# Linear attention block with a top-two mixture-of-experts feed-forward layer

A Trainium2 kernel in raw Bass, and a series of changes to it. Each change is traced through the code, then its result is given.

The kernel runs in three phases over 8192 tokens. Phase one walks 16 groups of 512 tokens, normalises them, forms queries, keys and values with high/low split matmuls, and sums keys with values in `kv`. Phase two walks the same groups, forms attention outputs, routes each token to experts, and scatters token rows from the two `rows` buffers into `xs` by the indices in `dest`. Phase three walks 135 items of 128 rows; each item is loaded, turned, passed through gate, up and down products with weights from one of two halves of `wbuf`, and added into `out` by an accumulating DMA. Each engine has its own instruction stream, and counting semaphores order every buffer and PSUM bank between engines.

## The inputs

The reference program's inputs, by name, type and shape:

~~~text
L0_attn_x: float32 [2, 4096, 512]
L0_attn_w_qkv: float32 [1536, 512]
L0_attn_w_proj: float32 [512, 512]
L0_attn_b_proj: float32 [512]
L0_ffn_router_logits: float32 [512, 8]
L0_ffn_gating_einsum: float32 [8, 2, 512, 512]
L0_ffn_linear: float32 [8, 512, 512]
L0_ffn_per_expert_scale: float32 [8]
L0_ffn_router_scale: float32 [512]
L0_c: float32 [2, 512]
L0_wmod: float32 [512, 3072]
~~~

## The kernel

This version passes the check below. Parts that the changes do not touch are left out, as marked.

~~~python
from contextlib import ExitStack
import numpy as np
import concourse.bass as bass
from concourse import mybir
F32 = mybir.dt.float32
F32R = mybir.dt.float32r
BF16 = mybir.dt.bfloat16
I32 = mybir.dt.int32
U32 = mybir.dt.uint32
ALU = mybir.AluOpType
ACT = mybir.ActivationFunctionType
AX = mybir.AxisListType
P = 128
B, S, C = 2, 4096, 512
E, H = 8, 512
HEAD = 32
NT = B * S
FC = C // P
GT = 512
TPG = GT // P
NG = NT // GT
GPB = NG // B
HG = C // P
LN_EPS = 1e-5
DEN_EPS = 1e-15
RMS_EPS = 1e-6
VW = 132
EW = FC * 2 * H + (H // P) * C
DOWN = FC * 2 * H
QW = 1536
QPE = EW // QW
CAP = NT + P
ROW = 528
W_AT, TOK_AT = C, C + E
META = 12
ITEMS = (2 * NT + E * (P - 1)) // P
RING = 4
SCAT = 16 * 2 * TPG
PASSES = ((0, 0), (0, 1), (1, 0))
def at_least(eng, sem, value):
    if isinstance(value, int) and value <= 0:
        return
    eng.wait_ge(sem, value)
class Steps:
    def __init__(self, eng, sem, each):
        self.eng, self.sem, self.each = eng, sem, each
    def begin(self, turn):
        self.base, self.n = turn * self.each, 0
    def did(self, ins):
        self.n += 1
        ins.then_inc(self.sem, 1)
    def settle(self, wait=at_least):
        wait(self.eng, self.sem, self.base + self.n)
    def end(self):
        assert self.n == self.each, (self.n, self.each)
def build(nc, x, c_t, wmod, wqkv, wproj, b_proj, r_w, r_scale, pes, moe_w, out):
    qd = nc.dram_tensor("q_split", (NG * 2 * P, FC * GT), F32, kind="Internal").ap()
    wd = nc.dram_tensor("expert_split", (E * QPE * P, 2 * QW), F32, kind="Internal").ap()
    mod_d = nc.dram_tensor("mod_rows", (B, 6 * C), F32, kind="Internal").ap()
    xs = nc.dram_tensor("expert_rows", (E * CAP + P, ROW), F32, kind="Internal").ap()
    keep, ph1, ph2, ph3 = ExitStack(), ExitStack(), ExitStack(), ExitStack()
    def sb(stack, name, shape, dt, side=None):
        return stack.enter_context(nc.sbuf_tensor(name, shape, dt, side=side) if side else nc.sbuf_tensor(name, shape, dt))
    def sem(name):
        return keep.enter_context(nc.semaphore(name))
    bank = [keep.enter_context(nc.psum_tensor(f"bank{i}", [P, 512], F32)) for i in range(8)]
# ... lines 67 to 72 left out
    lane = sb(keep, "lane", [P, 1], F32)
    item_no = sb(keep, "item_no", [P, ITEMS], F32)
    modcol = sb(keep, "modcol", [P, 2 * FC * B], F32)
    modbc = sb(keep, "modbc", [P, B, 4, C], F32)
# ... lines 77 to 83 left out
    tok_no = sb(keep, "tok_no", [P, TPG], F32)
    tables = sb(keep, "tables", [P, 2, ITEMS], I32)
    wq = [sb(ph1, f"wq_{k}", [P, FC, 3 * C], F32R) for k in ("hi", "lo")]
    raw = sb(ph1, "raw", [P, 2, QW], F32)
# ... lines 88 to 120 left out
    lnt = sb(ph2, "lnt", [P, C], F32)
    rows = [sb(ph2, f"rows{i}", [P, TPG, ROW], F32) for i in range(2)]
    h2t = sb(ph2, "h2t", [P, TPG, C], F32)
    sq_out = sb(ph2, "sq_out", [P, C], F32)
# ... lines 125 to 141 left out
    ntli = sb(ph2, "ntli", [P, E], I32)
    it_e, it_r, it_t = (sb(ph2, f"it_{i}", [P, ITEMS], F32) for i in range(3))
    ph2.close()
    wbuf = sb(ph3, "wbuf", [P, 2 * 2 * EW], F32R)
# ... lines 146 to 158 left out
    def f32(ap):
        return ap.bitcast(F32)
    T_B, Q_B, K_B, V_B, KV_B = bank[0:2], bank[2:4], bank[4], bank[5], bank[6:8]
    Y_B, D_B, N_B, R_B = bank[0:2], bank[2:4], bank[4:6], bank[6]
    XT_B, HT_B, G_B, U_B, O_B = bank[0], bank[1], bank[2], bank[3], bank[4]
# ... lines 164 to 184 left out
    s_r1, s_r2, s_mk, s_rank, s_ranku = sem("route_step"), sem("place_step"), sem("mask_ready"), sem("rank_done"), sem("rank_taken")
    s_rowm, s_free, s_dest, s_scat = sem("row_numbers"), sem("rows_free"), sem("dest_ready"), sem("rows_scattered")
    s_it, s_pad, s_padi = sem("item_step"), sem("pads_scattered"), sem("pad_rows_ready")
    s_w, s_xr, s_xt, s_xthi, s_xtlo, s_meta = sem("weights_loaded"), sem("rows_loaded"), sem("x_turned"), sem("x_hi_ready"), sem("x_lo_ready"), sem("meta_kept")
    s_g, s_u, s_ga, s_h, s_ht, s_hthi, s_htlo = sem("gate_done"), sem("up_done"), sem("gelu_ready"), sem("act_ready"), sem("act_turned"), sem("act_hi_ready"), sem("act_lo_ready")
    s_o, s_cur, s_gb0, s_gbr, s_or, s_add = sem("down_done"), sem("cur_ready"), sem("gb0_ready"), sem("gb_rows_step"), sem("out_rows_ready"), sem("rows_added")
    def wait_apart(eng, sem, value):
        at_least(eng, sem, value)
        if not isinstance(value, int):
            eng.sem_inc(s_passed, 1)
    def group_rows(t, g):
        return t[bass.ds(g * GT, GT), :].rearrange("(t p) c -> p t c", p=P)
    def batch_of(g):
        return g // GPB if isinstance(g, int) else (g >> 3) & 1
    assert GPB == 8
    def phase1_over(eng):
        eng.wait_ge(s_kv, 2 * NG)
        eng.wait_ge(s_qst, 32 * NG)
        eng.wait_ge(s_wst, 32 * E * QPE)
        eng.wait_ge(s_wga, 8)
# ... lines 205 to 209 left out
    ITEM_STEPS = 42
    block = keep.enter_context(nc.Block())
    @block.sync
    def _(sp):
        sp.dma_start(c_sb[:, :], c_t).then_inc(s_c, 16)
        sp.dma_start(xg[:, :, :], group_rows(x, 0)).then_inc(s_x, 16)
        def load_wmod(m):
            at_least(sp, s_modpe, m - 1)
            sp.dma_start(mod_stage[m % 2][:, :, :], wmod[:, m * C:(m + 1) * C].rearrange("(f p) n -> p f n", p=P)).then_inc(s_mod[m % 2], 16)
        def load_raw(turn, half, src):
            at_least(sp, s_lo, 2 * turn + half - 1)
            sp.dma_start(raw[:, half, :], src).then_inc(s_raw[half], 16)
# ... lines 222 to 234 left out
        def load_expert_raw(g, s):
            load_raw(FC // 2 + g, s, moe_w[bass.ds((2 * g + s) * P, P), :])
        def store_expert(g, s):
            sp.wait_ge(s_lo, FC + 2 * g + s + 1)
            for k in range(2):
                sp.dma_start(wd[bass.ds((2 * g + s) * P, P), k * QW:(k + 1) * QW], f32(sp_hl[k][:, :])).then_inc(s_wst, 16)
        for s in range(2):
            load_expert_raw(0, s)
        def group1(g, last=False):
            if not last:
                sp.wait_ge(s_T, TPG * (g + 1))
                sp.dma_start(xg[:, :, :], group_rows(x, g + 1)).then_inc(s_x, 16)
            store_expert(g, 0)
            if not last:
                load_expert_raw(g + 1, 0)
            sp.wait_ge(s_qlo, g + 1)
            for k in range(2):
                sp.dma_start(qd[bass.ds((2 * g + k) * P, P), :], f32(q_hl[k][:, :, :]).rearrange("p f t -> p (f t)")).then_inc(s_qst, 16)
            store_expert(g, 1)
            if not last:
                load_expert_raw(g + 1, 1)
        group1(0)
        with sp.Fori(1, NG - 1) as g:
            group1(g)
        group1(NG - 1, last=True)
        phase1_over(sp)
        def load_q(g):
            for k in range(2):
                sp.dma_start(f32(q2[k][:, :, :]).rearrange("p f t -> p (f t)"), qd[bass.ds((2 * g + k) * P, P), :]).then_inc(s_q2, 16)
        def load_x(g):
            sp.dma_start(xb[:, :, :], group_rows(x, g)).then_inc(s_x2, 16)
# ... lines 266 to 268 left out
        sp.dma_start(out[NT:NT + P, :], padrow[:, 0:C]).then_inc(s_zst, 16)
        def group2(g, last=False):
            if not last:
                sp.wait_ge(s_num, HG * (g + 1))
                load_q(g + 1)
            sp.wait_ge(s_x1, TPG * (g + 1))
            sp.dma_start(group_rows(out, g), x1[:, :, :]).then_inc(s_x1st, 16)
            if not last:
                load_x(g + 1)
        group2(0)
        with sp.Fori(1, NG - 1) as g:
            group2(g)
        group2(NG - 1, last=True)
        phase2_over(sp)
        def load_weights(e, half):
            for q in range(QPE):
                sp.dma_start(f32(wbuf[:, bass.ds(half * 2 * EW + q * 2 * QW, 2 * QW)]),
                             wd[bass.ds((e * QPE + q) * P, P), :]).then_inc(s_w, 16)
        def load_rows(i):
            r = sp.value_load(tables[0:1, 0, bass.ds(i, 1)], min_val=0, max_val=E * CAP)
            sp.dma_start(xrow[:, :], xs[bass.ds(r, P), :]).then_inc(s_xr, 16)
        def next_weights(i):
            e = sp.value_load(tables[0:1, 1, bass.ds(i, 1)], min_val=0, max_val=E - 1)
            e_before = sp.value_load(tables[0:1, 1, bass.ds(i - 1, 1)], min_val=0, max_val=E - 1)
            with sp.If(e > e_before):
                with sp.If(e < E - 1):
                    wait_apart(sp, s_w, 16 * QPE * (e + 1))
                    wait_apart(sp, s_o, i)
                    nxt = sp.value_load(tables[0:1, 1, bass.ds(i, 1)], min_val=0, max_val=E - 2) + 1
                    load_weights(nxt, nxt & 1)
        def item(i):
            sp.wait_ge(s_xt, i)
            wait_apart(sp, s_meta, i)
            load_rows(i)
        load_rows(0)
        for e in range(2):
            at_least(sp, s_w, 16 * QPE * e)
            load_weights(e, e)
        item(1)
        item(2)
        with sp.Fori(3, ITEMS) as i:
            next_weights(i - 2)
            item(i)
        next_weights(ITEMS - 2)
        sp.wait_ge(s_add, 16 * ITEMS)
    @block.gpsimd
    def _(pool):
        pool.memset(ident[:, :], 0.0).then_inc(s_id, 1)
        pool.memset(before[:, :], 1.0).then_inc(s_id, 1)
        pool.memset(ones[:, :], 1.0).then_inc(s_id, 1)
        pool.memset(headmask[:, :], 1.0).then_inc(s_id, 1)
        pool.wait_ge(s_id, 4)
        pool.affine_select(out=ident[:, :], in_=ident[:, :], compare_op=ALU.not_equal, fill=1.0, base=0,
                           pattern=[[-1, P]], channel_multiplier=1).then_inc(s_id, 1)
        pool.affine_select(out=before[:, :], in_=before[:, :], compare_op=ALU.is_gt, fill=0.0, base=0,
                           pattern=[[1, P]], channel_multiplier=-1).then_inc(s_id, 1)
        blocks = headmask[:, :].rearrange("p (a n) -> p a n", n=HEAD)
        pool.affine_select(out=blocks, in_=blocks, compare_op=ALU.is_ge, fill=0.0, base=0,
                           pattern=[[-HEAD, P // HEAD], [0, HEAD]], channel_multiplier=1).then_inc(s_id, 1)
        pool.wait_ge(s_id, 7)
        pool.affine_select(out=blocks, in_=blocks, compare_op=ALU.is_ge, fill=0.0, base=HEAD - 1,
                           pattern=[[HEAD, P // HEAD], [0, HEAD]], channel_multiplier=-1).then_inc(s_id, 1)
        pool.iota(iota_e[:, :], [[1, E]], base=0, channel_multiplier=0, allow_small_or_imprecise_dtypes=True).then_inc(s_id, 1)
        pool.iota(lane[:, :], [[1, 1]], base=0, channel_multiplier=1, allow_small_or_imprecise_dtypes=True).then_inc(s_id, 1)
        pool.iota(list_at[:, :], [[CAP, E]], base=0, channel_multiplier=0, allow_small_or_imprecise_dtypes=True).then_inc(s_id, 1)
        pool.iota(next_row[:, :], [[CAP, E]], base=0, channel_multiplier=0, allow_small_or_imprecise_dtypes=True).then_inc(s_id, 1)
        pool.iota(item_no[:, :], [[1, ITEMS]], base=0, channel_multiplier=0, allow_small_or_imprecise_dtypes=True).then_inc(s_id, 1)
        pool.iota(tok_no[:, :], [[P, TPG]], base=0, channel_multiplier=1, allow_small_or_imprecise_dtypes=True).then_inc(s_id, 1)
        def group1(g):
            pool.wait_ge(s_qhi, g + 1)
            at_least(pool, s_qst, 32 * g)
            pool.tensor_tensor(q_hl[1][:, :, :], qf[:, :, :], f32(q_hl[0][:, :, :]), ALU.subtract).then_inc(s_qlo, 1)
        group1(0)
        pool.wait_ge(s_modbc, 16 * B)
        pool.wait_ge(s_const, 16 * 5)
        for b in range(B):
            at_least(pool, s_wga, 4 * b)
            for f in range(FC):
                last = pool.tensor_tensor(mod_odd[:, f, :], wproj_f[:, f, :], modbc[:, b, 0, :], ALU.mult)
            last.then_inc(s_wga, 1)
            pool.wait_ge(s_wga, 4 * b + 1)
            pool.tensor_copy(wp[0][:, b, :, :], mod_odd[:, :, :]).then_inc(s_wga, 1)
            pool.wait_ge(s_wga, 4 * b + 2)
            pool.tensor_tensor(wp[1][:, b, :, :], mod_odd[:, :, :], f32(wp[0][:, b, :, :]), ALU.subtract).then_inc(s_wga, 1)
            pool.tensor_tensor(modbc[:, b, 0, :], modbc[:, b, 0, :], bproj[:, :], ALU.mult).then_inc(s_wga, 1)
        with pool.Fori(1, NG) as g:
            group1(g)
        phase1_over(pool)
        pool.memset(rows[0][:, :, C:], 0.0).then_inc(s_free, 1)
        pool.memset(rows[1][:, :, C:], 0.0)
        pool.memset(padrow[:, :], 0.0).then_inc(s_padi, 1)
        pool.wait_ge(s_padi, 1)
        pool.tensor_scalar(padrow[:, TOK_AT:TOK_AT + 1].bitcast(I32), lane[:, :], float(NT), None, ALU.add).then_inc(s_padi, 1)
        def add_bias(g):
            pool.wait_ge(s_x2, 16 * (g + 1))
            for t in range(TPG):
                pool.tensor_tensor(xb[:, t, :], xb[:, t, :], modbc[:, batch_of(g), 0, :] if isinstance(g, int) else
                                   modbc[:, bass.ds(batch_of(g), 1), 0, :].rearrange("p a n -> p (a n)"), ALU.add).then_inc(s_xb, 1)
        def low_on(g):
            for j in range(HG):
                pool.wait_ge(s_onhi, HG * g + j + 1)
                pool.tensor_tensor(on[1][:, j, :], onf[j % 2][:, :], f32(on[0][:, j, :]), ALU.subtract).then_inc(s_onlo, 1)
        def number_rows(g, par):
            if not isinstance(g, int) or g:
                wait_apart(pool, s_rowm, 2 * g)
            pool.tensor_copy(rows[par][:, :, TOK_AT].bitcast(I32), tok_no[:, :]).then_inc(s_rowm, 1)
            wait_apart(pool, s_rowm, 2 * g + 1)
            pool.tensor_scalar(tok_no[:, :], tok_no[:, :], float(GT), None, ALU.add).then_inc(s_rowm, 1)
        def scatter(g, par):
            pool.wait_ge(s_scat, SCAT * g)
            pool.sem_inc(s_free, 1)
            pool.wait_ge(s_dest, g + 1)
            wait_apart(pool, s_rowm, 2 * g + 1)
            for t in range(TPG):
                for k in range(2):
                    pool.indirect_dma_start(out=xs, out_offset=bass.IndirectOffsetOnAxis(dest[par][:, k, t:t + 1], 0),
                                            in_=rows[par][:, t, :], in_offset=None).then_inc(s_scat, 16)
        def group2(g, par, last=False, first=False):
            if not first:
                scatter(g - 1, 1 - par)
            number_rows(g, par)
            if not last:
                low_on(g + 1)
                add_bias(g + 1)
        low_on(0)
        add_bias(0)
        group2(0, 0, first=True)
        group2(1, 1)
        group2(2, 0)
        with pool.Fori(1, (NG - 2) // 2) as j:
            group2(2 * j + 1, 1)
            group2(2 * j + 2, 0)
        group2(NG - 1, 1, last=True)
        scatter(NG - 1, 1)
        pool.wait_ge(s_padi, 3)
        pool.wait_ge(s_scat, SCAT * NG)
        for e in range(E + 1):
            pool.indirect_dma_start(out=xs, out_offset=bass.IndirectOffsetOnAxis(pad_to[:, e:e + 1], 0),
                                    in_=padrow[:, :], in_offset=None).then_inc(s_pad, 16)
        phase2_over(pool)
        def item(i):
            pool.wait_ge(s_or, i + 1)
            wait_apart(pool, s_add, 16 * i)
            pool.indirect_dma_start(out=out, out_offset=bass.IndirectOffsetOnAxis(cur_tok[:, 0:1], 0), in_=orow[:, :],
                                    in_offset=None, compute_op=ALU.add).then_inc(s_add, 16)
        item(0)
        with pool.Fori(1, ITEMS) as i:
            item(i)
        pool.wait_ge(s_add, 16 * ITEMS)
    @block.scalar
    def _(act):
        act.preload_act_table_set("natural_log_exp_and_others")
        act.wait_ge(s_c, 16)
        act.activation(c_exp[:, :], c_sb[:, :], ACT.Exp, scale=-1.0).then_inc(s_cexp, 1)
        def split_hi(turn, half, dst, settled=None):
            act.wait_ge(s_raw[half], 16 * (turn + 1))
            if settled is not None:
                at_least(act, s_wst, settled)
            act.activation(dst, raw[:, half, :], ACT.Copy).then_inc(s_hi, 1)
        aln = Steps(act, s_aln, 1)
        def seed1(g):
            aln.begin(g)
            act.wait_ge(s_var, g + 1)
            aln.did(act.activation(lnv[:, :], ve[:, :], ACT.Ln))
            aln.settle()
            act.activation(y0[:, :], lnv[:, :], ACT.Exp, scale=-0.5).then_inc(s_seed, 1)
            aln.end()
        def hi1(g, t):
            act.wait_ge(s_hf, TPG * g + t + 1)
            act.activation(h_t[0][:, :, t * P:(t + 1) * P], hf[t % 2][:, :, :], ACT.Copy).then_inc(s_hhi, 1)
        seed1(0)
        for f in range(FC):
            split_hi(f // 2, f % 2, wq[0][:, f, :])
            hi1(0, f)
        act.wait_ge(s_modrow, 6)
        act.dma_start(mod_d.rearrange("b (m n) -> b m n", m=6), mod_row[:, :, :]).then_inc(s_modst, 16)
        act.wait_ge(s_modst, 16)
        act.wait_ge(s_col, 1)
        for b in range(B):
            act.dma_start(modbc[:, b, :, :].rearrange("p m n -> p (m n)"), mod_d[b, 2 * C:6 * C].partition_broadcast(P)).then_inc(s_modbc, 16)
        def group1(g, last=False):
            if not last:
                seed1(g + 1)
            for j in range(FC):
                act.wait_ge(s_q, FC * g + j + 1)
                if j == 0:
                    at_least(act, s_qlo, g)
                act.activation(qf[:, j, :], Q_B[j % 2][:, :], ACT.Relu).then_inc(s_qe, 1)
            at_least(act, s_qst, 32 * g)
            act.wait_ge(s_qe, FC * (g + 1))
            act.activation(q_hl[0][:, :, :], qf[:, :, :], ACT.Copy).then_inc(s_qhi, 1)
            split_hi(FC // 2 + g, 0, sp_hl[0][:, :], 32 * 2 * g)
            for t in range(TPG):
                act.wait_ge(s_k, TPG * g + t + 1)
                at_least(act, s_vk, TPG * g + t - 1)
                act.activation(k_sb[t % 2][:, :], K_B[:, :], ACT.Relu).then_inc(s_ke, 1)
                if not last:
                    hi1(g + 1, t)
                if t == 1:
                    split_hi(FC // 2 + g, 1, sp_hl[0][:, :], 32 * (2 * g + 1))
        group1(0)
        with act.Fori(1, NG - 1) as g:
            group1(g)
        group1(NG - 1, last=True)
# ... lines 473 to 490 left out
        def square(g, t, par):
            act.wait_ge(s_h2, TPG * g + t + 1)
            at_least(act, s_sq, TPG * g + t)
            if t == 0:
                at_least(act, s_var3, g)
            act.activation(sq_out[:, :], rows[par][:, t, 0:C], ACT.Square, accum_out=ss[:, t:t + 1]).then_inc(s_sq, 1)
        def group2(g, par, last=False):
            seed2(g, 0)
            square(g, 0, par)
            square(g, 1, par)
            seed2(g, 1)
            if last:
                square(g, 2, par)
                square(g, 3, par)
            else:
                den(g + 1, 0)
                den(g + 1, 1)
                on_hi(g + 1, 0)
                square(g, 2, par)
                on_hi(g + 1, 1)
                den(g + 1, 2)
                square(g, 3, par)
                den(g + 1, 3)
                on_hi(g + 1, 2)
                on_hi(g + 1, 3)
            for t in range(TPG):
                act.wait_ge(s_h2t, TPG * g + t + 1)
                at_least(act, s_lg, TPG * g)
                act.activation(h2t[:, t, :], Y_B[t % 2][:, :], ACT.Copy).then_inc(s_h2te, 1)
            aln3.begin(g)
            act.wait_ge(s_var3, g + 1)
            aln3.did(act.activation(ln3[:, :], ve3[:, :], ACT.Ln))
            aln3.settle()
            act.activation(y3[:, :], ln3[:, :], ACT.Exp, scale=-0.5).then_inc(s_seed3, 1)
            aln3.end()
            act.wait_ge(s_dl, g + 1)
            act.activation(ex[:, :, :], dl[:, :, :], ACT.Exp).then_inc(s_ex, 1)
        den(0, 0)
        den(0, 1)
        on_hi(0, 0)
        on_hi(0, 1)
        den(0, 2)
        den(0, 3)
        on_hi(0, 2)
        on_hi(0, 3)
        group2(0, 0)
        with act.Fori(0, (NG - 2) // 2) as j:
            group2(2 * j + 1, 1)
            group2(2 * j + 2, 0)
        group2(NG - 1, 1, last=True)
        phase2_over(act)
        act.preload_act_table(ACT.Gelu_apprx_tanh)
        def x_hi(i):
            act.wait_ge(s_xt, i + 1)
            at_least(act, s_u, i)
            act.activation(x_t[0][:, :], XT_B[:, :], ACT.Copy).then_inc(s_xthi, 1)
        def gelu(i):
            act.wait_ge(s_g, i + 1)
            at_least(act, s_h, i)
            act.activation(gact[:, :], G_B[:, :], ACT.Gelu_apprx_tanh).then_inc(s_ga, 1)
        def act_hi(i):
            act.wait_ge(s_ht, i + 1)
            at_least(act, s_o, i)
            act.activation(act_t[0][:, :], HT_B[:, :], ACT.Copy).then_inc(s_hthi, 1)
        def gb_rows(i):
            act.wait_ge(s_cur, 2 * (i + 1))
            act.activation(gb0[:, :], modbc[:, 0, 3, :], ACT.Copy, scale=in_b0[:, 0:1]).then_inc(s_gb0, 1)
        x_hi(0)
        gelu(0)
        x_hi(1)
        def item(i, last=False):
            gelu(i)
            act_hi(i - 1)
            if not last:
                x_hi(i + 1)
            gb_rows(i - 1)
        item(1)
        with act.Fori(2, ITEMS - 1) as i:
            item(i)
        item(ITEMS - 1, last=True)
        act_hi(ITEMS - 1)
        gb_rows(ITEMS - 1)
    @block.vector
    def _(dve):
        tt, ts, stt = dve.tensor_tensor, dve.tensor_scalar, dve.scalar_tensor_tensor
        dve.memset(kv[:, :, :, :], 0.0).then_inc(s_kv, NG)
        for i in range(2):
            dve.memset(v_sb[i][:, :, P:], 1.0).then_inc(s_vset, 1)
        setup = Steps(dve, s_vset, 0)
        setup.begin(0)
        setup.n = 2
        dve.wait_ge(s_c, 16)
        dve.wait_ge(s_cexp, 1)
        setup.did(ts(c_exp[:, :], c_exp[:, :], 1.0, None, ALU.add))
        setup.settle()
        setup.did(dve.reciprocal(c_exp[:, :], c_exp[:, :]))
        setup.settle()
        tt(silu_c[:, :], c_sb[:, :], c_exp[:, :], ALU.mult).then_inc(s_silu, 1)
        lns = Steps(dve, s_ln, 2 * TPG + 4)
        def stats1(g):
            lns.begin(g)
            dve.wait_ge(s_x, 16 * (g + 1))
            for t in range(TPG):
                lns.did(dve.bn_stats(st[:, t, :], xg[:, t, :]))
            lns.settle(wait_apart)
            for t in range(TPG):
                lns.did(dve.bn_aggr(mv[:, t, :], st[:, t, :]))
            lns.settle()
            ts(ve[:, :], mv[:, :, 1], LN_EPS, None, ALU.add).then_inc(s_var, 1)
            dve.wait_ge(s_seed, g + 1)
            newton(lns, y0[:, :], ve[:, :], nt1[:, :], nt2[:, :], None)
            for t in range(TPG):
                ts(xg[:, t, :], xg[:, t, :], mv[:, t, 0:1], nt2[:, t:t + 1], ALU.subtract, ALU.mult).then_inc(s_z, 1)
            lns.end()
        def newton(steps, y, v, a, res, factor):
            steps.did(tt(a, y, y, ALU.mult))
            steps.settle()
            steps.did(tt(a, a, v, ALU.mult))
            steps.settle()
            steps.did(ts(a, a, -0.5, 1.5, ALU.mult, ALU.add))
            steps.settle()
            if factor is None:
                steps.did(tt(res, y, a, ALU.mult))
            else:
                steps.did(stt(res, y, factor, a, ALU.mult, ALU.mult))
            steps.settle()
        def turn1(g, t):
            dve.wait_ge(s_T, TPG * g + t + 1)
# ... lines 619 to 657 left out
        def group1(g, last=False):
            if not last:
                stats1(g + 1)
            split_lo(FC // 2 + g, 0, sp_hl[0][:, :], sp_hl[1][:, :])
            for t in range(TPG):
                dve.wait_ge(s_v, TPG * g + t + 1)
                at_least(dve, s_vk, TPG * g + t - 1)
                dve.tensor_copy(v_sb[t % 2][:, :, 0:P], V_B[:, :].rearrange("p (a n) -> p a n", a=HG)).then_inc(s_ve, 1)
                if not last:
                    turn1(g + 1, t)
                if t == 1:
                    split_lo(FC // 2 + g, 1, sp_hl[0][:, :], sp_hl[1][:, :])
            dve.wait_ge(s_vk, TPG * (g + 1))
            dve.wait_ge(s_kv, NG + g)
            for a in range(2):
                b = batch_of(g)
                acc = (kv[:, b, 2 * a:2 * a + 2, 0:P + 1] if isinstance(b, int) else
                       kv[:, bass.ds(b, 1), 2 * a:2 * a + 2, 0:P + 1].rearrange("p b a n -> p (b a) n"))
                last_add = tt(acc, acc, KV_B[a][:, 0:2 * VW].rearrange("p (a n) -> p a n", a=2)[:, :, 0:P + 1], ALU.add)
            last_add.then_inc(s_kv, 1)
        group1(0)
        with dve.Fori(1, NG - 1) as g:
            group1(g)
        group1(NG - 1, last=True)
# ... lines 682 to 724 left out
        def norm2(g, t, par):
            dve.wait_ge(s_free, g + 1)
            b = batch_of(g)
            def bc(k):
                return modbc[:, b, k, :] if isinstance(b, int) else modbc[:, bass.ds(b, 1), k, :].rearrange("p a n -> p (a n)")
# ... lines 730 to 732 left out
            l2.settle()
            stt(rows[par][:, t, 0:C], lnt[:, :], rstd2[:, t:t + 1], bc(1), ALU.mult, ALU.add).then_inc(s_h2, 1)
        r1 = Steps(dve, s_r1, 4 + 1 + 2 * TPG + 4 + 10)
        r2 = Steps(dve, s_r2, 4)
        def per_row(ap):
            return ap.unsqueeze(2).to_broadcast([P, TPG, E])
        def per_expert(ap):
            return ap.unsqueeze(1).to_broadcast([P, TPG, E])
        def route(g, par):
# ... lines 742 to 781 left out
            r1.settle()
            dve.wait_ge(s_free, g + 1)
            r1.did(tt(rows[par][:, :, W_AT:W_AT + E], wts[:, :, :], per_expert(pes_bc[:, :]), ALU.mult))
            r1.end()
        def place(g, par):
# ... lines 787 to 794 left out
            r2.did(dve.tensor_reduce(destf[:, :, :], chosen[:, :, :, :], AX.X, ALU.add))
            dve.wait_ge(s_free, g + 1)
            dve.wait_ge(s_r1, r1.each * (g + 1))
            r2.settle()
            dve.tensor_copy(dest[par][:, :, :], destf[:, :, :]).then_inc(s_dest, 1)
            r2.end()
        def group2(g, par, last=False, first=False):
            l2.begin(g)
            residual(g, 0)
            if not first:
                place(g - 1, 1 - par)
            residual(g, 1)
            rstd2_of(g, 0)
            norm2(g, 0, par)
            norm2(g, 1, par)
            residual(g, 2)
            residual(g, 3)
            rstd2_of(g, 1)
            if not last:
                divide(g + 1, 0)
            norm2(g, 2, par)
            if not last:
                divide(g + 1, 1)
            norm2(g, 3, par)
            if not last:
                divide(g + 1, 2)
                divide(g + 1, 3)
            l2.end()
            route(g, par)
        for j in range(HG):
            divide(0, j)
        group2(0, 0, first=True)
        with dve.Fori(0, (NG - 2) // 2) as j:
            group2(2 * j + 1, 1)
            group2(2 * j + 2, 0)
        group2(NG - 1, 1, last=True)
        place(NG - 1, 1)
        its = Steps(dve, s_it, ITEM_STEPS)
        its.begin(0)
        def step(ins):
            its.did(ins)
            its.settle()
# ... lines 837 to 859 left out
        step(dve.tensor_copy(tables[:, 1, :], it_e[:, :]))
        its.end()
        phase2_over(dve)
        def x_lo(i):
            dve.wait_ge(s_xthi, i + 1)
            at_least(dve, s_u, i)
            tt(x_t[1][:, :], XT_B[:, :], f32(x_t[0][:, :]), ALU.subtract).then_inc(s_xtlo, 1)
        def keep_meta(i):
            dve.wait_ge(s_xr, 16 * (i + 1))
            dve.tensor_copy(meta[:, bass.ds((i % RING if isinstance(i, int) else i & (RING - 1)) * META, META)],
                            xrow[:, W_AT:W_AT + META]).then_inc(s_meta, 1)
        def glu(i):
            dve.wait_ge(s_u, i + 1)
            dve.wait_ge(s_ga, i + 1)
            at_least(dve, s_ht, i)
            tt(hact[:, :], U_B[:, :], gact[:, :], ALU.mult).then_inc(s_h, 1)
        def act_lo(i):
            dve.wait_ge(s_hthi, i + 1)
            tt(act_t[1][:, :], HT_B[:, :], f32(act_t[0][:, :]), ALU.subtract).then_inc(s_htlo, 1)
        gbs = Steps(dve, s_gbr, 3)
        def out_rows(i):
            gbs.begin(i)
            at = (i % RING if isinstance(i, int) else i & (RING - 1)) * META
            e = dve.value_load(tables[0:1, 1, bass.ds(i, 1)], min_val=0, max_val=E - 1)
            at_least(dve, s_add, 16 * i)
            dve.wait_ge(s_meta, i + 1)
            gbs.did(dve.tensor_copy(cur_w[:, :], meta[:, bass.ds(at + e, 1)]))
            gbs.did(dve.tensor_copy(cur_tok[:, :], meta[:, bass.ds(at + E, 1)].bitcast(U32)))
            gbs.settle()
            ts(in_b0[:, :], cur_tok[:, :], float(S), None, ALU.is_lt).then_inc(s_cur, 1)
            ts(in_b1[:, :], cur_tok[:, :], float(S), None, ALU.is_ge).then_inc(s_cur, 1)
            dve.wait_ge(s_cur, 2 * (i + 1))
            dve.wait_ge(s_gb0, i + 1)
            gbs.did(stt(gbr[:, :], modbc[:, 1, 3, :], in_b1[:, 0:1], gb0[:, :], ALU.mult, ALU.add))
            dve.wait_ge(s_o, i + 1)
            gbs.settle()
            stt(orow[:, :], O_B[:, :], cur_w[:, 0:1], gbr[:, :], ALU.mult, ALU.mult).then_inc(s_or, 1)
            gbs.end()
        keep_meta(0)
        x_lo(0)
        glu(0)
        keep_meta(1)
        x_lo(1)
        def item(i, last=False):
            act_lo(i - 1)
            glu(i)
            if not last:
                keep_meta(i + 1)
                x_lo(i + 1)
            out_rows(i - 1)
        item(1)
        with dve.Fori(2, ITEMS - 1) as i:
            item(i)
        item(ITEMS - 1, last=True)
        act_lo(ITEMS - 1)
        out_rows(ITEMS - 1)
    @block.tensor
    def _(pe):
        mm = pe.matmul
        pe.wait_ge(s_silu, 1)
        for m in range(6):
            pe.wait_ge(s_mod[m % 2], 16 * (m // 2 + 1))
            at_least(pe, s_modrow, m - 1)
            for f in range(FC):
                last = mm(Q_B[m % 2][0:B, :], silu_c[:, f * B:(f + 1) * B], mod_stage[m % 2][:, f, :], start=(f == 0), stop=(f == FC - 1))
            last.then_inc(s_modpe, 1)
            if m == 1:
                pe.wait_ge(s_id, 6)
                pe.wait_ge(s_modrow, 2)
                for r in range(2 * FC):
                    last = pe.transpose(K_B[:, r * B:(r + 1) * B], mod_row[:, r // FC, r % FC * P:(r % FC + 1) * P], ident[0:B, 0:B])
                last.then_inc(s_colpe, 1)
                def turn(g, t):
                    pe.wait_ge(s_z, TPG * g + t + 1)
                    at_least(pe, s_hf, TPG * g + t - 1)
                    for f in range(FC):
                        last = pe.transpose(T_B[t % 2][:, f * P:(f + 1) * P], xg[:, t, f * P:(f + 1) * P], ident[:, :])
                    last.then_inc(s_T, 1)
                for t in range(TPG):
                    turn(0, t)
        def product(dst, parts, n, stationary, moving):
            k = 0
            for f in range(n):
                for a, b in PASSES[:parts]:
                    last = mm(dst, stationary(a, f), moving(b, f), start=(k == 0), stop=(k == parts * n - 1))
                    k += 1
            return last
        def kv_sums(g, t):
            pe.wait_ge(s_ke, TPG * g + t + 1)
            pe.wait_ge(s_ve, TPG * g + t + 1)
            if t == 0:
                pe.wait_ge(s_kv, NG + g)
            for a in range(HG):
                last = mm(KV_B[a // 2][:, a % 2 * VW:a % 2 * VW + P + 1], k_sb[t % 2][:, a * P:(a + 1) * P], v_sb[t % 2][:, a, 0:P + 1],
                          start=(t == 0 and a % 2 == 0), stop=(t == TPG - 1), skip_group_check=True)
            last.then_inc(s_vk, 1)
        def group1(g, last=False):
            pe.wait_ge(s_hlo, TPG * (g + 1))
            for j in range(FC):
                at_least(pe, s_qe, FC * g + j - 1)
                product(Q_B[j % 2][:, :], 3, FC, lambda a, f: wq[a][:, f, j * P:(j + 1) * P],
                        lambda b, f: h_t[b][:, f, :]).then_inc(s_q, 1)
            for t in range(TPG):
                at_least(pe, s_ke, TPG * g + t)
                product(K_B[:, :], 3, FC, lambda a, f: h_t[a][:, f, t * P:(t + 1) * P],
                        lambda b, f: wq[b][:, f, C:2 * C]).then_inc(s_k, 1)
                at_least(pe, s_ve, TPG * g + t)
                product(V_B[:, :], 3, FC, lambda a, f: h_t[a][:, f, t * P:(t + 1) * P],
                        lambda b, f: wq[b][:, f, 2 * C:3 * C]).then_inc(s_v, 1)
                if not last:
                    turn(g + 1, t)
                if t:
                    kv_sums(g, t - 1)
            kv_sums(g, TPG - 1)
        pe.wait_ge(s_lo, FC)
        pe.wait_ge(s_modrow, 6)
        group1(0)
        with pe.Fori(1, NG - 1) as g:
            group1(g)
        group1(NG - 1, last=True)
# ... lines 980 to 988 left out
        def rank(g):
# ... lines 990 to 997 left out
            last.then_inc(s_rank, 1)
        def group2(g, par, b_next, first=False):
            b = batch_of(g)
            pe.wait_ge(s_onlo, HG * (g + 1))
            for t in range(TPG):
                at_least(pe, s_x1, TPG * g + t - 1)
                if t == 0:
                    at_least(pe, s_h2te, TPG * g)
                product(Y_B[t % 2][:, :], 3, FC, lambda a, f: on[a][:, f, t * P:(t + 1) * P],
                        lambda k, f: wp[k][:, b, f, :] if isinstance(b, int) else
                        wp[k][:, bass.ds(b, 1), f, :].rearrange("p a n -> p (a n)")).then_inc(s_y, 1)
                if t == 0 and not first:
                    rank(g - 1)
            if b_next is not None:
                attend(g + 1, b_next)
            pe.wait_ge(s_x1, TPG * (g + 1))
            at_least(pe, s_ranku, g)
            def logits(t):
                pe.wait_ge(s_h2te, TPG * g + t + 1)
                for f in range(FC):
                    last = mm(R_B[:, t * E:(t + 1) * E], h2t[:, t, f * P:(f + 1) * P], rw[:, f, :], start=(f == 0), stop=(f == FC - 1))
                last.then_inc(s_lg, 1)
            for t in range(TPG):
                pe.wait_ge(s_h2, TPG * g + t + 1)
                at_least(pe, s_h2te, TPG * g + t - 1)
                for f in range(FC):
                    last = pe.transpose(Y_B[t % 2][:, f * P:(f + 1) * P], rows[par][:, t, f * P:(f + 1) * P], ident[:, :])
                last.then_inc(s_h2t, 1)
                if t:
                    logits(t - 1)
            logits(TPG - 1)
        attend(0, 0)
        group2(0, 0, 0, first=True)
        with pe.Fori(0, (GPB - 2) // 2) as j:
            group2(2 * j + 1, 1, 0)
            group2(2 * j + 2, 0, 0)
        with pe.Fori((GPB - 2) // 2, (NG - 2) // 2) as j:
            group2(2 * j + 1, 1, 1)
            group2(2 * j + 2, 0, 1)
        group2(NG - 1, 1, None)
        rank(NG - 1)
        phase2_over(pe)
        def expert_of(i):
            return pe.value_load(tables[0:1, 1, bass.ds(i, 1)], min_val=0, max_val=E - 1)
        def weights(e, at):
            base = pe.snap((e & 1) * (2 * EW), min_val=0, max_val=2 * EW)
            return lambda k, f: wbuf[:, bass.ds(base + (at(f) // QW * 2 * QW + k * QW + at(f) % QW), 512)]
        def turn_rows(i):
            pe.wait_ge(s_xr, 16 * (i + 1))
            at_least(pe, s_xtlo, i)
            for f in range(FC):
                last = pe.transpose(XT_B[:, f * P:(f + 1) * P], xrow[:, f * P:(f + 1) * P], ident[:, :])
            last.then_inc(s_xt, 1)
        def gate(i, e):
            pe.wait_ge(s_xtlo, i + 1)
            pe.wait_ge(s_w, 16 * QPE * (e + 1))
            at_least(pe, s_ga, i)
            product(G_B[:, :], 3, FC, lambda a, f: x_t[a][:, f * P:(f + 1) * P], weights(e, lambda f: f * 2 * H)).then_inc(s_g, 1)
        def up(i, e):
            at_least(pe, s_h, i)
            product(U_B[:, :], 3, FC, lambda a, f: x_t[a][:, f * P:(f + 1) * P], weights(e, lambda f: f * 2 * H + H)).then_inc(s_u, 1)
        def turn_act(i):
            pe.wait_ge(s_h, i + 1)
            at_least(pe, s_htlo, i)
            for f in range(H // P):
                last = pe.transpose(HT_B[:, f * P:(f + 1) * P], hact[:, f * P:(f + 1) * P], ident[:, :])
            last.then_inc(s_ht, 1)
        def down(i, e):
            pe.wait_ge(s_htlo, i + 1)
            at_least(pe, s_or, i)
            product(O_B[:, :], 3, H // P, lambda a, f: act_t[a][:, f * P:(f + 1) * P], weights(e, lambda f: DOWN + f * C)).then_inc(s_o, 1)
        turn_rows(0)
        e = expert_of(0)
        gate(0, e)
        up(0, e)
        turn_rows(1)
        def item(i, last=False):
            e, e_before = expert_of(i), expert_of(i - 1)
            gate(i, e)
            turn_act(i - 1)
            up(i, e)
            if not last:
                turn_rows(i + 1)
            down(i - 1, e_before)
        item(1)
        with pe.Fori(2, ITEMS - 1) as i:
            item(i)
        item(ITEMS - 1, last=True)
        turn_act(ITEMS - 1)
        down(ITEMS - 1, expert_of(ITEMS - 1))
    ph3.close()
    keep.close()
def laid_out(i):
    def chunks(a):
        return np.ascontiguousarray(a.reshape(-1, P, a.shape[1]).transpose(1, 0, 2).reshape(P, -1))
    gate = i["L0_ffn_gating_einsum"].transpose(0, 3, 1, 2).reshape(E, C, 2 * H)
    experts = np.stack([np.concatenate([chunks(gate[e]), chunks(i["L0_ffn_linear"][e])], axis=1) for e in range(E)])
    experts = np.ascontiguousarray(experts.reshape(E, P, QPE, QW).transpose(0, 2, 1, 3).reshape(E * QPE * P, QW))
    return {
        "x": np.ascontiguousarray(i["L0_attn_x"].reshape(NT, C)),
        "c_t": chunks(i["L0_c"].T),
        "wmod": np.ascontiguousarray(i["L0_wmod"]),
        "wqkv": chunks(i["L0_attn_w_qkv"].T),
        "wproj": chunks(i["L0_attn_w_proj"].T),
        "b_proj": np.ascontiguousarray(i["L0_attn_b_proj"]),
        "r_w": chunks(i["L0_ffn_router_logits"]),
        "r_scale": chunks(i["L0_ffn_router_scale"].reshape(C, 1)),
        "pes": np.ascontiguousarray(i["L0_ffn_per_expert_scale"]),
        "moe_w": experts,
    }
def kernel(**inputs):
    from concourse import bacc
    from concourse.bass_utils import run_bass_kernel_spmd
    nc = bacc.Bacc("TRN2", target_bir_lowering=False, num_devices=1)
    arrays = laid_out({k: np.asarray(v) for k, v in inputs.items()})
    aps = {n: nc.dram_tensor(f"in_{n}", a.shape, F32, kind="ExternalInput").ap() for n, a in arrays.items()}
    out = nc.dram_tensor("out_rows", (NT + P, C), F32, kind="ExternalOutput").ap()
    build(nc, out=out, **aps)
    got = run_bass_kernel_spmd(nc, [{f"in_{n}": a for n, a in arrays.items()}], core_ids=[0])
    return got.results[0]["out_rows"][:NT].reshape(B, S, C)
~~~

## The check

Each version is built for the chip and then run in the instruction-level simulator with its race detector on. The run must end, and the outputs must be finite and agree with the reference within bounds. A version can fail by a data race (a PSUM bank conflict among them), a semaphore race, a deadlock, NaN or inf, wrong values, a read of memory that it has not written, or a refusal by the build. The simulator fills memory that was never written with NaN and refuses most reads of bytes that still belong to an earlier tile.

## Change 1, to the kernel above

~~~diff
--- before.py
+++ after.py
@@ -393,9 +393,7 @@
         low_on(0)
         add_bias(0)
         group2(0, 0, first=True)
-        group2(1, 1)
-        group2(2, 0)
-        with pool.Fori(1, (NG - 2) // 2) as j:
+        with pool.Fori(0, (NG - 2) // 2) as j:
             group2(2 * j + 1, 1)
             group2(2 * j + 2, 0)
         group2(NG - 1, 1, last=True)
~~~

Pool's second-phase loop now starts at j = 0 and takes in groups 1 and 2, which were written out before it. Two things are to be checked: whether `scatter(g - 1, 1 - par)`, with register waits that begin at zero on `s_scat`, still orders `dest[0]` and `rows[0]` in the first turn, and whether `number_rows` writes `rows[1]` and steps `tok_no` in the right order there.

In turn j = 0, `group2(2 * j + 1, 1)` calls `scatter(0, 0)`. Its `pool.wait_ge(s_scat, SCAT * g)` asks for 0, and no scatter has been issued before it. `s_free` goes from the memset's 1 to 2. The scatters then wait for `s_dest` >= 1, raised by the copy into `dest[0]` in `place(0, 0)`, and for `s_rowm` >= 1, raised by group 0's token-number copy.

Later in that turn `scatter(1, 1)` waits for `s_scat` >= 128, all 8 × 16 increments of `scatter(0, 0)`, before it raises `s_free` to 3. `norm2`, `route` and `place` of group 2 wait for 3 before they write `rows[0]` or `dest[0]`. The reuse is ordered.

`number_rows(0, 0)` leaves `s_rowm` at 2. With g = 1 in a register the first wait asks for 2, so `tok_no` has been stepped. The copy into `rows[1]` makes 3, the second wait asks for 3, and the add of 512 follows. No scatter has read `rows[1]` yet. The 7 turns cover groups 1 to 14.

Verdict: it passes the check.

Result: the version passed the check.

## Change 2, to the kernel above

~~~diff
--- before.py
+++ after.py
@@ -354,8 +354,8 @@
         with pool.Fori(1, NG) as g:
             group1(g)
         phase1_over(pool)
-        pool.memset(rows[0][:, :, C:], 0.0).then_inc(s_free, 1)
-        pool.memset(rows[1][:, :, C:], 0.0)
+        for i in range(2):
+            pool.memset(rows[i][:, :, C:], 0.0).then_inc(s_scat, SCAT)
         pool.memset(padrow[:, :], 0.0).then_inc(s_padi, 1)
         pool.wait_ge(s_padi, 1)
         pool.tensor_scalar(padrow[:, TOK_AT:TOK_AT + 1].bitcast(I32), lane[:, :], float(NT), None, ALU.add).then_inc(s_padi, 1)
@@ -370,7 +370,8 @@
                 pool.tensor_tensor(on[1][:, j, :], onf[j % 2][:, :], f32(on[0][:, j, :]), ALU.subtract).then_inc(s_onlo, 1)
         def number_rows(g, par):
             if not isinstance(g, int) or g:
-                wait_apart(pool, s_rowm, 2 * g)
+                pool.wait_ge(s_rowm, 2 * g)
+            wait_apart(pool, s_scat, SCAT * (g + 1))
             pool.tensor_copy(rows[par][:, :, TOK_AT].bitcast(I32), tok_no[:, :]).then_inc(s_rowm, 1)
             wait_apart(pool, s_rowm, 2 * g + 1)
             pool.tensor_scalar(tok_no[:, :], tok_no[:, :], float(GT), None, ALU.add).then_inc(s_rowm, 1)
~~~

Both row-tail memsets now add `SCAT` to `s_scat`, the first no longer increments `s_free`, and `number_rows` also waits on `s_scat`. Two things are to be checked: whether `s_free` reaches `g + 1` for `norm2(g)` without depending on anything that waits for `norm2(g)`, and whether every wait on `s_scat` covers the scatters that must have finished reading `rows`.

The printed increment of `s_free` that remains is `pool.sem_inc(s_free, 1)` in `scatter`. Pool first reaches it in `group2(1, 1)`, behind `group2(0, 0, first=True)`, which runs `low_on(1)`. On the vector engine `norm2` of group 0 starts with `dve.wait_ge(s_free, g + 1)`: it needs 1 and finds 0, so `s_h2` stays at 0. On the scalar engine `square(g, 0, par)` needs `s_h2` >= 1 and stands before `on_hi(g + 1, 0)`.

The calls `on_hi(0, 0)` to `on_hi(0, 3)` match the counts 1 to 4 that `low_on(0)` takes from `s_onhi`. `low_on(1)` needs 5, so Pool stops in front of `scatter(0, 0)`. The circle of Pool, vector and scalar engines is closed.

The memsets put 256 into `s_scat`, so the wait of `scatter(1, 1)`, asking for 128, is met without group 0's scatters. `number_rows(2, 0)` asks for 384, and the Trainium skill ("DMA: Bandwidth & Descriptors") warns that increments of DMAs in flight together mix. That second fault on `rows[0]` lies behind the stop in group 0.

Verdict: it deadlocks.

Result: the version deadlocked.

~~~text
DeadlockException: Deadlock detected!
simulate(): machine quiescent with 41 timeline(s) still parked — deadlock:
  core 0 I-1271: parked on DeviceAcquire { device: Engine { engine: Activation, component: WAIT_STAGE }, role: OTHER, parts: DeviceParts { mask: 65535, mode: 0 } }
  core 0 I-1271: parked on SemWait { wait: SyncWait { sync_type: semaphore, id: 162, ant_name: Some("h2_ready"), wait_mode: sem_ge_imm, wait_value: Some(1), wait_reg: None }, receive_overhead_ns: 8 }
  core 0 I-1273: parked on DeviceAcquire { device: Engine { engine: Activation, component: WAIT_STAGE }, role: OTHER, parts: DeviceParts { mask: 65535, mode: 0 } }
  core 0 I-206: parked on SemWait { wait: SyncWait { sync_type: semaphore, id: 157, ant_name: Some("x1_ready"), wait_mode: sem_ge_imm, wait_value: Some(4), wait_reg: None }, receive_overhead_ns: 0 }
[cut]
~~~

## Change 3, to the kernel above

~~~diff
--- before.py
+++ after.py
@@ -564,8 +564,7 @@
             if not last:
                 x_hi(i + 1)
             gb_rows(i - 1)
-        item(1)
-        with act.Fori(2, ITEMS - 1) as i:
+        with act.Fori(1, ITEMS - 1) as i:
             item(i)
         item(ITEMS - 1, last=True)
         act_hi(ITEMS - 1)
~~~

The scalar engine's expert loop now starts at item 1, which was written out before it. Two things are to be checked: whether `act_hi(i - 1)` and `gb_rows(i - 1)`, with register wait values at i = 1, still wait for the producers and readers of item 0, and whether `x_hi(i + 1)` in that turn rewrites `x_t[0]` only after `up` has read it.

Before the loop the scalar engine runs `x_hi(0)`, `gelu(0)` and `x_hi(1)`. In the turn i = 1, `act_hi(i - 1)` waits for `s_ht` >= 1, raised by the last transpose of `turn_act(0)`. Its `at_least(act, s_o, i)` becomes a register wait for 0. `act_t[0]` has no earlier reader, because `down` for item 0 waits for `s_htlo` >= 1, which follows this copy. `gb_rows(i - 1)` waits for `s_cur` >= 2, the two increments of `out_rows(0)`, and `gb0` gets its first write here. Item 0's producers are all awaited.

`x_hi(i + 1)` is `x_hi(2)`, with waits for `s_xt` >= 3 and `s_u` >= 2. The last matmul of item 1's `up` raises `s_u` to 2. The Trainium skill ("TensorE: Matmul & The Clock Gate") states that matmuls complete in program order, so item 1's `gate` has read `x_t[0]` too. That `gate` waited for `s_xtlo` >= 2, so `x_lo(1)` has also finished. The loop covers items 1 to 133, and item 134 follows.

Verdict: it passes the check.

Result: the version passed the check.
